# Placement of the weight, bias and zero-fill loads in the sync engine's queue, with the zero fill of the gram operand split by buffer

A Trainium2 kernel in raw Bass, reviewed for correctness before it was run.

## The reference

~~~python
import numpy as np
import jax
import jax.numpy as jnp
def _softmax(x, axis=-1):
    return jax.nn.softmax(x, axis=axis)
def _gelu(x):
    return jax.nn.gelu(x, approximate=True)
def _silu(x):
    return jax.nn.silu(x)
def _sigmoid(x):
    return jax.nn.sigmoid(x)
def _layernorm(x, axis=-1, eps=1e-05):
    m = jnp.mean(x, axis=axis, keepdims=True)
    v = jnp.var(x, axis=axis, keepdims=True)
    return (x - m) / jnp.sqrt(v + eps)
def _scatter_add(tgt, idx, src, axis=0):
    return tgt.at[idx].add(src)
def _segment_sum(src, seg, n):
    return jax.ops.segment_sum(src, seg, n)
kernel_name = 'mk_dlrm_tower_d1_rec_r8_426d9d'
def setup_inputs(seed: int=0):
    np.random.seed(seed)
    _w = jnp.asarray
    def _rec_inputs():
        import jax
        import jax.numpy as jnp
        _tk = jax.random.key(seed)
        dense_ctx = jax.random.normal(jax.random.fold_in(_tk, 190), (512, 16), jnp.float32)
        ids = jnp.stack([jax.random.randint(jax.random.fold_in(_tk, 200 + f), (512,), 0, v, jnp.int32) for f, v in enumerate([125000, 1250, 125000, 1250, 12500, 1000, 1000, 1000, 125000, 1250, 12500, 12500, 1250, 1250, 1000, 12500, 1250, 12500, 1000, 1000, 1250, 1000, 1250, 1250, 1250, 1250, 12500, 1000, 12500, 1250, 1250, 1000, 1000, 1250, 1250, 1250, 1000, 1250, 1000])], axis=1)
        tbl_0 = 0.05 * jax.random.normal(jax.random.fold_in(_tk, 500 + 0), (125000, 64), jnp.float32)
        tbl_1 = 0.05 * jax.random.normal(jax.random.fold_in(_tk, 500 + 1), (1250, 64), jnp.float32)
        tbl_2 = 0.05 * jax.random.normal(jax.random.fold_in(_tk, 500 + 2), (125000, 64), jnp.float32)
        tbl_3 = 0.05 * jax.random.normal(jax.random.fold_in(_tk, 500 + 3), (1250, 64), jnp.float32)
        tbl_4 = 0.05 * jax.random.normal(jax.random.fold_in(_tk, 500 + 4), (12500, 64), jnp.float32)
        tbl_5 = 0.05 * jax.random.normal(jax.random.fold_in(_tk, 500 + 5), (1000, 64), jnp.float32)
        tbl_6 = 0.05 * jax.random.normal(jax.random.fold_in(_tk, 500 + 6), (1000, 64), jnp.float32)
        tbl_7 = 0.05 * jax.random.normal(jax.random.fold_in(_tk, 500 + 7), (1000, 64), jnp.float32)
        tbl_8 = 0.05 * jax.random.normal(jax.random.fold_in(_tk, 500 + 8), (125000, 64), jnp.float32)
        tbl_9 = 0.05 * jax.random.normal(jax.random.fold_in(_tk, 500 + 9), (1250, 64), jnp.float32)
        tbl_10 = 0.05 * jax.random.normal(jax.random.fold_in(_tk, 500 + 10), (12500, 64), jnp.float32)
        tbl_11 = 0.05 * jax.random.normal(jax.random.fold_in(_tk, 500 + 11), (12500, 64), jnp.float32)
        tbl_12 = 0.05 * jax.random.normal(jax.random.fold_in(_tk, 500 + 12), (1250, 64), jnp.float32)
        tbl_13 = 0.05 * jax.random.normal(jax.random.fold_in(_tk, 500 + 13), (1250, 64), jnp.float32)
        tbl_14 = 0.05 * jax.random.normal(jax.random.fold_in(_tk, 500 + 14), (1000, 64), jnp.float32)
        tbl_15 = 0.05 * jax.random.normal(jax.random.fold_in(_tk, 500 + 15), (12500, 64), jnp.float32)
        tbl_16 = 0.05 * jax.random.normal(jax.random.fold_in(_tk, 500 + 16), (1250, 64), jnp.float32)
        tbl_17 = 0.05 * jax.random.normal(jax.random.fold_in(_tk, 500 + 17), (12500, 64), jnp.float32)
        tbl_18 = 0.05 * jax.random.normal(jax.random.fold_in(_tk, 500 + 18), (1000, 64), jnp.float32)
        tbl_19 = 0.05 * jax.random.normal(jax.random.fold_in(_tk, 500 + 19), (1000, 64), jnp.float32)
        tbl_20 = 0.05 * jax.random.normal(jax.random.fold_in(_tk, 500 + 20), (1250, 64), jnp.float32)
        tbl_21 = 0.05 * jax.random.normal(jax.random.fold_in(_tk, 500 + 21), (1000, 64), jnp.float32)
        tbl_22 = 0.05 * jax.random.normal(jax.random.fold_in(_tk, 500 + 22), (1250, 64), jnp.float32)
        tbl_23 = 0.05 * jax.random.normal(jax.random.fold_in(_tk, 500 + 23), (1250, 64), jnp.float32)
        tbl_24 = 0.05 * jax.random.normal(jax.random.fold_in(_tk, 500 + 24), (1250, 64), jnp.float32)
        tbl_25 = 0.05 * jax.random.normal(jax.random.fold_in(_tk, 500 + 25), (1250, 64), jnp.float32)
        tbl_26 = 0.05 * jax.random.normal(jax.random.fold_in(_tk, 500 + 26), (12500, 64), jnp.float32)
        tbl_27 = 0.05 * jax.random.normal(jax.random.fold_in(_tk, 500 + 27), (1000, 64), jnp.float32)
        tbl_28 = 0.05 * jax.random.normal(jax.random.fold_in(_tk, 500 + 28), (12500, 64), jnp.float32)
        tbl_29 = 0.05 * jax.random.normal(jax.random.fold_in(_tk, 500 + 29), (1250, 64), jnp.float32)
        tbl_30 = 0.05 * jax.random.normal(jax.random.fold_in(_tk, 500 + 30), (1250, 64), jnp.float32)
        tbl_31 = 0.05 * jax.random.normal(jax.random.fold_in(_tk, 500 + 31), (1000, 64), jnp.float32)
        tbl_32 = 0.05 * jax.random.normal(jax.random.fold_in(_tk, 500 + 32), (1000, 64), jnp.float32)
        tbl_33 = 0.05 * jax.random.normal(jax.random.fold_in(_tk, 500 + 33), (1250, 64), jnp.float32)
        tbl_34 = 0.05 * jax.random.normal(jax.random.fold_in(_tk, 500 + 34), (1250, 64), jnp.float32)
        tbl_35 = 0.05 * jax.random.normal(jax.random.fold_in(_tk, 500 + 35), (1250, 64), jnp.float32)
        tbl_36 = 0.05 * jax.random.normal(jax.random.fold_in(_tk, 500 + 36), (1000, 64), jnp.float32)
        tbl_37 = 0.05 * jax.random.normal(jax.random.fold_in(_tk, 500 + 37), (1250, 64), jnp.float32)
        tbl_38 = 0.05 * jax.random.normal(jax.random.fold_in(_tk, 500 + 38), (1000, 64), jnp.float32)
        _rk = jax.random.fold_in(_tk, 7)
        W_top1 = 0.0363456 * jax.random.normal(jax.random.fold_in(_tk, 801), (757, 512), jnp.float32)
        W_top2 = 0.0441942 * jax.random.normal(jax.random.fold_in(_tk, 802), (512, 256), jnp.float32)
        W_top3 = 0.0625 * jax.random.normal(jax.random.fold_in(_tk, 803), (256, 1), jnp.float32)
        b_top1 = jnp.zeros((512,), jnp.float32)
        b_top2 = jnp.zeros((256,), jnp.float32)
        return (dense_ctx, ids, tbl_0, tbl_1, tbl_2, tbl_3, tbl_4, tbl_5, tbl_6, tbl_7, tbl_8, tbl_9, tbl_10, tbl_11, tbl_12, tbl_13, tbl_14, tbl_15, tbl_16, tbl_17, tbl_18, tbl_19, tbl_20, tbl_21, tbl_22, tbl_23, tbl_24, tbl_25, tbl_26, tbl_27, tbl_28, tbl_29, tbl_30, tbl_31, tbl_32, tbl_33, tbl_34, tbl_35, tbl_36, tbl_37, tbl_38, W_top1, b_top1, W_top2, b_top2, W_top3)
    dense_ctx, ids, tbl_0, tbl_1, tbl_2, tbl_3, tbl_4, tbl_5, tbl_6, tbl_7, tbl_8, tbl_9, tbl_10, tbl_11, tbl_12, tbl_13, tbl_14, tbl_15, tbl_16, tbl_17, tbl_18, tbl_19, tbl_20, tbl_21, tbl_22, tbl_23, tbl_24, tbl_25, tbl_26, tbl_27, tbl_28, tbl_29, tbl_30, tbl_31, tbl_32, tbl_33, tbl_34, tbl_35, tbl_36, tbl_37, tbl_38, W_top1, b_top1, W_top2, b_top2, W_top3 = _rec_inputs()
    def _L0_rec_setup():
        import jax, jax.numpy as jnp
        import numpy as np
        B, F_FIELDS, D = (2048, 39, 64)
        key = jax.random.key(seed)
        x = jax.random.normal(key, (B, F_FIELDS, D), dtype=jnp.float32)
        return {'x': x}
    _L0_rec_all = _L0_rec_setup()
    _L0_rec_in = {k: v for k, v in _L0_rec_all.items() if k in ()}
    del _L0_rec_all
    return {'dense_ctx': dense_ctx, 'ids': ids, 'tbl_0': tbl_0, 'tbl_1': tbl_1, 'tbl_2': tbl_2, 'tbl_3': tbl_3, 'tbl_4': tbl_4, 'tbl_5': tbl_5, 'tbl_6': tbl_6, 'tbl_7': tbl_7, 'tbl_8': tbl_8, 'tbl_9': tbl_9, 'tbl_10': tbl_10, 'tbl_11': tbl_11, 'tbl_12': tbl_12, 'tbl_13': tbl_13, 'tbl_14': tbl_14, 'tbl_15': tbl_15, 'tbl_16': tbl_16, 'tbl_17': tbl_17, 'tbl_18': tbl_18, 'tbl_19': tbl_19, 'tbl_20': tbl_20, 'tbl_21': tbl_21, 'tbl_22': tbl_22, 'tbl_23': tbl_23, 'tbl_24': tbl_24, 'tbl_25': tbl_25, 'tbl_26': tbl_26, 'tbl_27': tbl_27, 'tbl_28': tbl_28, 'tbl_29': tbl_29, 'tbl_30': tbl_30, 'tbl_31': tbl_31, 'tbl_32': tbl_32, 'tbl_33': tbl_33, 'tbl_34': tbl_34, 'tbl_35': tbl_35, 'tbl_36': tbl_36, 'tbl_37': tbl_37, 'tbl_38': tbl_38, 'W_top1': W_top1, 'b_top1': b_top1, 'W_top2': W_top2, 'b_top2': b_top2, 'W_top3': W_top3}
def reference(dense_ctx, ids, tbl_0, tbl_1, tbl_2, tbl_3, tbl_4, tbl_5, tbl_6, tbl_7, tbl_8, tbl_9, tbl_10, tbl_11, tbl_12, tbl_13, tbl_14, tbl_15, tbl_16, tbl_17, tbl_18, tbl_19, tbl_20, tbl_21, tbl_22, tbl_23, tbl_24, tbl_25, tbl_26, tbl_27, tbl_28, tbl_29, tbl_30, tbl_31, tbl_32, tbl_33, tbl_34, tbl_35, tbl_36, tbl_37, tbl_38, W_top1, b_top1, W_top2, b_top2, W_top3):
    import jax
    import jax.numpy as jnp
    def _L0_rec_ref(x):
        import jax, jax.numpy as jnp
        import numpy as np
        B, F_FIELDS, D = (2048, 39, 64)
        F = x.shape[1]
        gram = jnp.einsum('bfd,bgd->bfg', x, x)
        row, col = jnp.triu_indices(F, k=1)
        return gram[:, row, col]
    e = jnp.stack([tbl_0[ids[:, 0]], tbl_1[ids[:, 1]], tbl_2[ids[:, 2]], tbl_3[ids[:, 3]], tbl_4[ids[:, 4]], tbl_5[ids[:, 5]], tbl_6[ids[:, 6]], tbl_7[ids[:, 7]], tbl_8[ids[:, 8]], tbl_9[ids[:, 9]], tbl_10[ids[:, 10]], tbl_11[ids[:, 11]], tbl_12[ids[:, 12]], tbl_13[ids[:, 13]], tbl_14[ids[:, 14]], tbl_15[ids[:, 15]], tbl_16[ids[:, 16]], tbl_17[ids[:, 17]], tbl_18[ids[:, 18]], tbl_19[ids[:, 19]], tbl_20[ids[:, 20]], tbl_21[ids[:, 21]], tbl_22[ids[:, 22]], tbl_23[ids[:, 23]], tbl_24[ids[:, 24]], tbl_25[ids[:, 25]], tbl_26[ids[:, 26]], tbl_27[ids[:, 27]], tbl_28[ids[:, 28]], tbl_29[ids[:, 29]], tbl_30[ids[:, 30]], tbl_31[ids[:, 31]], tbl_32[ids[:, 32]], tbl_33[ids[:, 33]], tbl_34[ids[:, 34]], tbl_35[ids[:, 35]], tbl_36[ids[:, 36]], tbl_37[ids[:, 37]], tbl_38[ids[:, 38]]], axis=1)
    z = _L0_rec_ref(e)
    z = z.reshape(z.shape[0], -1)
    h = jnp.concatenate([z, dense_ctx], axis=1)
    h = jnp.maximum(h @ W_top1 + b_top1, 0.0)
    h = jnp.maximum(h @ W_top2 + b_top2, 0.0)
    y = h @ W_top3
    return y
_drawn_inputs = setup_inputs
def setup_inputs(seed=0):
    import zlib
    import numpy as np
    out = dict(_drawn_inputs(seed))
    spreads = {'b_top1': (0.0, 0.1), 'b_top2': (0.0, 0.1)}
    factors = {'tbl_0': 2.712, 'tbl_29': 2.686}
    for name, (base, spread) in spreads.items():
        noise = np.random.default_rng([zlib.crc32(name.encode()), seed]).standard_normal(out[name].shape)
        drawn = base * np.exp(spread * noise) if base else spread * noise
        out[name] = jnp.asarray(drawn.astype(out[name].dtype))
    for name, factor in factors.items():
        out[name] = (out[name] * factor).astype(out[name].dtype)
    return out
~~~

## The kernel before

This version passed the check below.

~~~python
import concourse.bass as bass
from concourse import mybir
from contextlib import ExitStack
FIELDS = 39
DIM = 64
BATCH = 512
TILE = 128
TILES = BATCH // TILE
PAIRS = TILE // 2
GW = 2 * FIELDS
PER_BANK = 512 // GW
GRAM_BATCHES = -(-PAIRS // PER_BANK)
GRAM_BANKS = 3
GROUP = 8
GROUPS = -(-FIELDS // GROUP)
DENSE = 16
H1, H2 = 512, 256
M1, M2 = H1 // 128, H2 // 128
TP = 125
ROWS_OF = [125000, 1250, 125000, 1250, 12500, 1000, 1000, 1000, 125000, 1250, 12500, 12500, 1250,
           1250, 1000, 12500, 1250, 12500, 1000, 1000, 1250, 1000, 1250, 1250, 1250, 1250,
           12500, 1000, 12500, 1250, 1250, 1000, 1000, 1250, 1250, 1250, 1000, 1250, 1000]
GATHER_FIELDS = 25
_small_first = sorted(range(FIELDS), key=lambda f: (ROWS_OF[f], f))
ONE_HOT = _small_first[:FIELDS - GATHER_FIELDS]
GATHERED = [f for f in range(FIELDS) if f not in ONE_HOT]
ORDER = GATHERED + ONE_HOT
FIRST_HOT = len(GATHERED)
GATHER_GROUPS = -(-FIRST_HOT // GROUP)
KC = [ROWS_OF[f] // TP for f in ONE_HOT]
KC_MAX = max(KC)
KC_KINDS = sorted(set(KC))
assert all(ROWS_OF[f] % TP == 0 for f in ONE_HOT)
PARTS = 3
PARTS_W = PARTS * DIM
IDS_LOT = 3
CHUNKS = 7
BLOCKS = []
_at, _g = 0, FIELDS - 1
while _g > 0:
    _n = min(CHUNKS, _g)
    BLOCKS.append((_at, _g, _g - _n + 1, _n))
    _at, _g = _at + _g, _g - _n
DENSE_ROWS = 8
DENSE_AT = 128 - DENSE_ROWS
DENSE_CHUNK = BLOCKS[-1][3]
PAD_AT = 96
REPACKS = 2 * len(BLOCKS)
assert BLOCKS[-1][0] >= DENSE_AT and BLOCKS[-1][0] + BLOCKS[-1][1] <= 128
def zt_rows():
    rows = [[-1] * CHUNKS for _ in range(128)]
    for at, _, g0, n in BLOCKS:
        for c in range(n):
            for f in range(g0 + c):
                a, b = sorted((ORDER[f], ORDER[g0 + c]))
                rows[at + f][c] = a * FIELDS - a * (a + 1) // 2 + (b - a - 1)
    z = FIELDS * (FIELDS - 1) // 2
    for c in range(DENSE // DENSE_ROWS):
        for r in range(DENSE_ROWS):
            rows[DENSE_AT + r][DENSE_CHUNK + c] = z + c * DENSE_ROWS + r
    return rows
HOTS = len(ONE_HOT)
def hots(first, last):
    return [("hot", s) for s in range(first, last + 1)]
STEPS = (hots(0, 1) + [("turn", 0, 0)] + hots(2, 2) + [("turn", 0, 1)] + hots(3, 4) + [("turn", 0, 2)]
         + hots(5, 7) + [("turn", 1, 0), ("turn", 0, 3)] + hots(8, 9) + [("turn", 1, 1)]
         + hots(10, 12) + [("turn", 1, 2), ("turn", 1, 3)] + hots(13, HOTS - 1)
         + [("turn", 0, 4), ("turn", 1, 4), ("gram", 0), ("turn", 2, 4), ("turn", 2, 0), ("gram", 1), ("l1", 0)]
         + [("turn", 2, 1), ("l2", 0), ("turn", 2, 2), ("l3", 0), ("turn", 2, 3), ("gram", 2), ("l1", 1)]
         + [("turn", 3, 4), ("l2", 1), ("turn", 3, 0), ("l3", 1), ("turn", 3, 1), ("l1", 2)]
         + [("turn", 3, 2), ("turn", 3, 3), ("gram", 3), ("l2", 2), ("l3", 2), ("l1", 3), ("l2", 3), ("l3", 3)])
TURNS = [step[1:] for step in STEPS if step[0] == "turn"]
assert sorted(TURNS) == [(t, k) for t in range(TILES) for k in range(GROUPS)]
assert [s[1] for s in STEPS if s[0] == "hot"] == list(range(HOTS))
def group_slots(k):
    return range(GROUP * k, min(GROUP * k + GROUP, FIELDS))
def gathered_slots(k):
    return range(GROUP * k, min(GROUP * k + GROUP, FIRST_HOT))
def evens_on_dve(t):
    return t >= 2
def even_count(n):
    return sum(evens_on_dve(t) == evens_on_dve(TURNS[n][0]) for t, _ in TURNS[:n + 1])
def last_turn(t):
    return max(n for n, turn in enumerate(TURNS) if turn[0] == t)
def gram_count(e, n):
    return (n + 1 - e) // 2
def batch_pairs(q):
    return range(PER_BANK * q, min(PER_BANK * q + PER_BANK, PAIRS))
def dlrm_kernel(nc, tables, ids, ids_hot, denseT, w1, b1, w2, b2, w3, eye, zeros, out):
    f32, i32 = mybir.dt.float32, mybir.dt.int32
    bf16, f16 = mybir.dt.bfloat16, mybir.dt.float16
    ACT = mybir.ActivationFunctionType
    ALU = mybir.AluOpType
    with ExitStack() as ctx:
        def sb(name, shape, dt=f32):
            return ctx.enter_context(nc.sbuf_tensor(name, shape, dt))
        def pb(name):
            return ctx.enter_context(nc.psum_tensor(name, [128, 512], f32))
        def sem(name):
            return ctx.enter_context(nc.semaphore(name))
        idx = sb("idx", [128, TILES * FIRST_HOT], i32)
        ident = sb("ident", [128, 128])
        emb = sb("emb", [128, TILES, FIELDS * DIM])
        embT = sb("embT", [128, 2, TILE * FIELDS])
        grams = sb("grams", [GW, 2, GW, PAIRS])
        zT = sb("zT", [128, 2, CHUNKS, TILE])
        w1_sb = sb("w1_sb", [128, CHUNKS, H1])
        w2_sb = sb("w2_sb", [128, M1, H2])
        w3_sb = sb("w3_sb", [128, M2])
        b1_sb = sb("b1_sb", [128, M1])
        b2_sb = sb("b2_sb", [128, M2])
        h1 = sb("h1", [128, M1, TILE])
        h2 = sb("h2", [128, M2, TILE])
        y = sb("y", [1, BATCH])
        ids_all = sb("ids_all", [TP, 2, IDS_LOT, BATCH], i32)
        first_row = sb("first_row", [TP, len(KC_KINDS), 2])
        chunk_of = sb("chunk_of", [TP, 2, 2, BATCH], f16)
        hot = sb("hot", [TP, 2, KC_MAX, BATCH], bf16)
        parts = sb("parts", [TP, PARTS, KC_MAX, PARTS, DIM])
        upper = parts[:, :, :, :, :].bitcast(bf16).rearrange("p i k a (d two) -> p i k a d two", two=2)
        upper_row = parts[:, :, :, :, :].bitcast(bf16).rearrange("p i k a (d two) -> p i k (a d) two", two=2)
        turn_ps = [pb(f"turn_ps{i}") for i in range(2)]
        gram_ps = [pb(f"gram_ps{i}") for i in range(GRAM_BANKS)]
        wide_ps = [pb(f"wide_ps{i}") for i in range(2)]
        head_ps = pb("head_ps")
        h2_ps = head_ps[:, 0:M2 * TILE]
        y_ps = head_ps[0:1, M2 * TILE:(M2 + 1) * TILE]
        ids_in = sem("ids_in")
        ids_lot_in = [sem(f"ids_lot_in{i}") for i in range(-(-HOTS // IDS_LOT))]
        ident_in = sem("ident_in")
        w1_in = sem("w1_in")
        small_in = sem("small_in")
        table_in = [sem(f"table_in{i}") for i in range(PARTS)]
        zt_cleared = sem("zt_cleared")
        first_row_made = sem("first_row_made")
        chunk_of_made = sem("chunk_of_made")
        second_made = sem("second_made")
        zeros_in = sem("zeros_in")
        parts_made = sem("parts_made")
        hot_made = sem("hot_made")
        hot_done = sem("hot_done")
        hot_out = sem("hot_out")
        dense_in = [sem(f"dense_in{i}") for i in range(2)]
        gathered = [[sem(f"gathered{t}_{k}") for k in range(GATHER_GROUPS)] for t in range(TILES)]
        turned = sem("turned")
        even_out = {True: sem("even_out_dve"), False: sem("even_out_act")}
        odd_out = sem("odd_out")
        gram_done = sem("gram_done")
        gram_out = [sem("gram_out_dve"), sem("gram_out_act")]
        repacked = [sem(f"repacked{i}") for i in range(2)]
        repacked_by_pool = sem("repacked_by_pool")
        l1_done = sem("l1_done")
        h1_out = sem("h1_out")
        l2_done = sem("l2_done")
        h2_out = sem("h2_out")
        l3_done = sem("l3_done")
        y_out = sem("y_out")
        stored = sem("stored")
        block = ctx.enter_context(nc.Block())
        def repack(eng, t, s, done):
            if t >= 2:
                eng.wait_ge(l1_done, 2 * (t - 1))
            for e in range(2):
                eng.wait_ge(gram_out[e], gram_count(e, GRAM_BATCHES * (t + 1)))
            for at, rows, g0, n in BLOCKS:
                src = grams[FIELDS * s:FIELDS * s + rows, t % 2, FIELDS * s + g0:FIELDS * s + g0 + n, :]
                eng.dma_start(zT[at:at + rows, t % 2, 0:n, PAIRS * s:PAIRS * (s + 1)], src).then_inc(done, 16)
        @block.sync
        def _(sp):
            def load_table(s):
                if s >= PARTS:
                    sp.wait_ge(hot_done, 2 * (s - PARTS + 1))
                sp.dma_start(parts[:, s % PARTS, 0:KC[s], 0, :],
                             tables[ONE_HOT[s]].rearrange("(p k) d -> p k d", k=KC[s])).then_inc(table_in[s % PARTS], 16)
            def load_ids_lot(n):
                lot = slice(IDS_LOT * n, min(IDS_LOT * n + IDS_LOT, HOTS))
                count = lot.stop - lot.start
                if n >= 2:
                    sp.wait_ge(chunk_of_made, IDS_LOT * (n - 1))
                src = ids_hot[lot, :].rearrange("(o s) b -> o (s b)", o=1).to_broadcast([TP, count * BATCH])
                sp.dma_start(ids_all[:, n % 2, 0:count, :].rearrange("p s b -> p (s b)"), src).then_inc(ids_lot_in[n], 16)
            sp.dma_start(idx[:, :], ids).then_inc(ids_in, 16)
            load_table(0)
            load_ids_lot(0)
            sp.dma_start(ident[:, :], eye).then_inc(ident_in, 16)
            load_table(1)
            load_ids_lot(1)
            load_table(2)
            sp.dma_start(w1_sb[:, :, :], w1.rearrange("p (c n) -> p c n", c=CHUNKS)).then_inc(w1_in, 16)
            sp.dma_start(w2_sb[:, :, :], w2.rearrange("(k p) n -> p k n", p=128)).then_inc(small_in, 16)
            with nc.allow_non_contiguous_dma(reason="a few hundred words"):
                sp.dma_start(w3_sb[:, :], w3.rearrange("(k p) o -> p (k o)", p=128)).then_inc(small_in, 16)
                sp.dma_start(b1_sb[:, :], b1.rearrange("(k p) -> p k", p=128)).then_inc(small_in, 16)
                sp.dma_start(b2_sb[:, :], b2.rearrange("(k p) -> p k", p=128)).then_inc(small_in, 16)
            sp.dma_start(embT[DIM:128, :, :].rearrange("p i n -> p (i n)"),
                         zeros.rearrange("(o n) -> o n", o=1).to_broadcast([128 - DIM, 2 * TILE * FIELDS])).then_inc(zeros_in, 16)
            for s in range(PARTS, HOTS):
                if s % IDS_LOT == IDS_LOT - 1 and IDS_LOT < s < HOTS - 1:
                    load_ids_lot((s + 1) // IDS_LOT)
                load_table(s)
            sp.wait_ge(zt_cleared, 1)
            for t in range(TILES):
                i = t % 2
                if t >= 2:
                    sp.wait_ge(l1_done, 2 * (t - 1))
                for c in range(DENSE // DENSE_ROWS):
                    sp.dma_start(zT[DENSE_AT:128, i, DENSE_CHUNK + c, :],
                                 denseT[DENSE_ROWS * c:DENSE_ROWS * (c + 1), TILE * t:TILE * (t + 1)])\
                      .then_inc(dense_in[i], 16)
                repack(sp, t, 0, repacked[i])
                if t < TILES - 1:
                    repack(sp, t, 1, repacked[i])
            sp.wait_ge(y_out, TILES)
            sp.dma_start(out.rearrange("b o -> o b"), y[:, :]).then_inc(stored, 16)
            sp.wait_ge(stored, 16)
        @block.gpsimd
        def _(pool):
            for i, kc in enumerate(KC_KINDS):
                ins = pool.iota(first_row[:, i, :], [[-(kc // 2), 2]], base=0, channel_multiplier=-kc,
                                allow_small_or_imprecise_dtypes=True)
            ins.then_inc(first_row_made, 1)
            pool.wait_ge(ids_in, 16)
            for t in range(TILES):
                for k in range(GATHER_GROUPS):
                    for f in gathered_slots(k):
                        at = t * FIRST_HOT + f
                        pool.indirect_dma_start(
                            out=emb[:, t, DIM * f:DIM * (f + 1)], out_offset=None, in_=tables[ORDER[f]],
                            in_offset=bass.IndirectOffsetOnAxis(ap=idx[:, at:at + 1], axis=0),
                        ).then_inc(gathered[t][k], 16)
            pool.wait_ge(zt_cleared, 1)
            repack(pool, TILES - 1, 1, repacked_by_pool)
        def take_turned(copy, eng, t, k, odd, done):
            n = TURNS.index((t, k))
            slots = [f for f in group_slots(k) if f % 2 == odd]
            if t >= 2:
                eng.wait_ge(gram_done, GRAM_BATCHES * (t - 1))
            eng.wait_ge(turned, n + 1)
            src = turn_ps[n % 2][DIM * odd:DIM * odd + DIM, 0:TILE * len(slots)]
            dst = embT[0:DIM, t % 2, :].rearrange("d (b f) -> d f b", f=FIELDS)[:, slots[0]:slots[-1] + 1:2, :]
            copy(dst, src.rearrange("d (f b) -> d f b", b=TILE)).then_inc(done, 1)
        def take_grams(copy, eng, t, e):
            if t >= 2:
                eng.wait_ge(repacked[t % 2], 16 * REPACKS * (t // 2))
            for q in range(GRAM_BATCHES):
                n = GRAM_BATCHES * t + q
                if n % 2 != e:
                    continue
                pr = batch_pairs(q)
                eng.wait_ge(gram_done, n + 1)
                src = gram_ps[n % GRAM_BANKS][0:GW, 0:GW * len(pr)].rearrange("r (j n) -> r n j", n=GW)
                copy(grams[:, t % 2, :, pr[0]:pr[-1] + 1], src).then_inc(gram_out[e], 1)
        @block.vector
        def _(dve):
            def prepare_hot(s):
                i, kc = s % PARTS, KC[s]
                dve.wait_ge(table_in[i], 16 * (s // PARTS + 1))
                nc.vector.tensor_tensor(parts[:, i, 0:kc, 1, :], parts[:, i, 0:kc, 0, :], upper[:, i, 0:kc, 0, :, 1],
                                        ALU.subtract).then_inc(second_made, 1)
                dve.wait_ge(chunk_of_made, s + 1)
                if s >= 2:
                    dve.wait_ge(hot_done, 2 * (s - 1))
                for k in range(kc // 2):
                    ins = nc.vector.tensor_scalar(hot[:, s % 2, k:kc:kc // 2, :], chunk_of[:, s % 2, :, :],
                                                  float(k), None, ALU.is_equal)
                ins.then_inc(hot_made, 1)
                dve.wait_ge(second_made, s + 1)
                nc.vector.tensor_tensor(parts[:, i, 0:kc, 2, :], parts[:, i, 0:kc, 1, :], upper[:, i, 0:kc, 1, :, 1],
                                        ALU.subtract).then_inc(parts_made, 1)
            def sum_hot(s):
                slot = FIRST_HOT + s
                for half in range(2):
                    dve.wait_ge(hot_done, 2 * s + half + 1)
                    src = wide_ps[half][:, 0:2 * PARTS_W].rearrange("b (t a d) -> b t d a", t=2, a=PARTS)
                    nc.vector.tensor_reduce(emb[:, 2 * half:2 * half + 2, DIM * slot:DIM * (slot + 1)], src,
                                            op=ALU.add, axis=mybir.AxisListType.X).then_inc(hot_out, 1)
            for step in STEPS:
                if step[0] == "hot":
                    prepare_hot(step[1])
                    if step[1] == 0:
                        nc.vector.memset(zT[PAD_AT:128, :, :, :], 0.0).then_inc(zt_cleared, 1)
                    if step[1] >= 1:
                        sum_hot(step[1] - 1)
                    if step[1] == HOTS - 1:
                        sum_hot(step[1])
                elif step[0] == "turn" and evens_on_dve(step[1]):
                    take_turned(nc.vector.tensor_copy, dve, step[1], step[2], 0, even_out[True])
                elif step[0] == "gram":
                    take_grams(nc.vector.tensor_copy, dve, step[1], 0)
        @block.scalar
        def _(act):
            def copy(dst, src):
                return nc.scalar.activation(dst, src, ACT.Copy)
            def place_ids(s):
                kind = KC_KINDS.index(KC[s])
                if s == 0:
                    act.wait_ge(first_row_made, 1)
                if s % IDS_LOT == 0:
                    act.wait_ge(ids_lot_in[s // IDS_LOT], 16)
                if s >= 2:
                    act.wait_ge(hot_made, s - 1)
                for half in range(2):
                    ins = nc.scalar.activation(chunk_of[:, s % 2, half, :], ids_all[:, s // IDS_LOT % 2, s % IDS_LOT, :],
                                               ACT.Identity, bias=first_row[:, kind, half:half + 1])
                ins.then_inc(chunk_of_made, 1)
            def take_l1(t):
                if t == 0:
                    act.wait_ge(small_in, 16 * 4)
                else:
                    act.wait_ge(l2_done, t)
                for half in range(2):
                    act.wait_ge(l1_done, 2 * t + half + 1)
                    for m in (2 * half, 2 * half + 1):
                        ins = nc.scalar.activation(h1[:, m, :], wide_ps[half][:, TILE * (m % 2):TILE * (m % 2) + TILE],
                                                   ACT.Relu, bias=b1_sb[:, m:m + 1])
                    ins.then_inc(h1_out, 1)
            def take_l2(t):
                act.wait_ge(l2_done, t + 1)
                if t >= 1:
                    act.wait_ge(l3_done, t)
                for m in range(M2):
                    ins = nc.scalar.activation(h2[:, m, :], h2_ps[:, TILE * m:TILE * m + TILE],
                                               ACT.Relu, bias=b2_sb[:, m:m + 1])
                ins.then_inc(h2_out, 1)
            def take_l3(t):
                act.wait_ge(l3_done, t + 1)
                copy(y[:, TILE * t:TILE * (t + 1)], y_ps).then_inc(y_out, 1)
            place_ids(0)
            for step in STEPS:
                if step[0] == "hot":
                    if step[1] + 1 < HOTS:
                        place_ids(step[1] + 1)
                elif step[0] == "turn":
                    t, k = step[1:]
                    if not evens_on_dve(t):
                        take_turned(copy, act, t, k, 0, even_out[False])
                    take_turned(copy, act, t, k, 1, odd_out)
                elif step[0] == "gram":
                    take_grams(copy, act, step[1], 1)
                elif step[0] == "l1":
                    take_l1(step[1])
                elif step[0] == "l2":
                    take_l2(step[1])
                else:
                    take_l3(step[1])
        @block.tensor
        def _(pe):
            def look_up(s):
                i, kc = s % PARTS, KC[s]
                pe.wait_ge(hot_made, s + 1)
                pe.wait_ge(parts_made, s + 1)
                for t in range(TILES):
                    if s >= 1 and t % 2 == 0:
                        pe.wait_ge(hot_out, 2 * (s - 1) + t // 2 + 1)
                    for k in range(kc):
                        ins = nc.tensor.matmul(wide_ps[t // 2][:, PARTS_W * (t % 2):PARTS_W * (t % 2 + 1)],
                                               hot[:, s % 2, k, TILE * t:TILE * (t + 1)], upper_row[:, i, k, :, 1],
                                               start=(k == 0), stop=(k == kc - 1))
                    if t % 2:
                        ins.then_inc(hot_done, 1)
            def turn(t, k):
                n = TURNS.index((t, k))
                slots = group_slots(k)
                if slots[0] < FIRST_HOT:
                    pe.wait_ge(gathered[t][k], 16 * len(gathered_slots(k)))
                if slots[-1] >= FIRST_HOT:
                    pe.wait_ge(hot_out, 2 * (slots[-1] - FIRST_HOT) + t // 2 + 1)
                if n >= 2:
                    pe.wait_ge(even_out[evens_on_dve(TURNS[n - 2][0])], even_count(n - 2))
                    pe.wait_ge(odd_out, n - 1)
                for j, f in enumerate(slots[::2]):
                    w = DIM * min(2, FIELDS - f)
                    ins = nc.tensor.transpose(turn_ps[n % 2][0:w, TILE * j:TILE * (j + 1)],
                                              emb[:, t, DIM * f:DIM * f + w], ident[:, :])
                ins.then_inc(turned, 1)
            def gram(t):
                n = last_turn(t)
                pe.wait_ge(even_out[evens_on_dve(t)], even_count(n))
                pe.wait_ge(odd_out, n + 1)
                if t == 0:
                    pe.wait_ge(zeros_in, 16)
                for q in range(GRAM_BATCHES):
                    n = GRAM_BATCHES * t + q
                    if n >= GRAM_BANKS:
                        last = n - GRAM_BANKS
                        pe.wait_ge(gram_out[last % 2], gram_count(last % 2, last + 1))
                    for c, j in enumerate(batch_pairs(q)):
                        pair = embT[:, t % 2, GW * j:GW * (j + 1)]
                        ins = nc.tensor.matmul(gram_ps[n % GRAM_BANKS][0:GW, GW * c:GW * (c + 1)], pair, pair,
                                               start=True, stop=True)
                    ins.then_inc(gram_done, 1)
            def layer1(t):
                i = t % 2
                if t == 0:
                    pe.wait_ge(w1_in, 16)
                    pe.wait_ge(small_in, 16 * 4)
                    pe.wait_ge(hot_out, 2 * HOTS)
                pe.wait_ge(dense_in[i], 16 * (DENSE // DENSE_ROWS) * (t // 2 + 1))
                if t < TILES - 1:
                    pe.wait_ge(repacked[i], 16 * REPACKS * (t // 2 + 1))
                else:
                    pe.wait_ge(repacked[i], 16 * (REPACKS * (t // 2) + len(BLOCKS)))
                    pe.wait_ge(repacked_by_pool, 16 * len(BLOCKS))
                for half in range(2):
                    if t >= 1:
                        pe.wait_ge(h1_out, 2 * (t - 1) + half + 1)
                    for m in (2 * half, 2 * half + 1):
                        for c in range(CHUNKS):
                            ins = nc.tensor.matmul(wide_ps[half][:, TILE * (m % 2):TILE * (m % 2) + TILE],
                                                   w1_sb[:, c, 128 * m:128 * (m + 1)], zT[:, i, c, :],
                                                   start=(c == 0), stop=(c == CHUNKS - 1))
                    ins.then_inc(l1_done, 1)
            def layer2(t):
                if t >= 1:
                    pe.wait_ge(y_out, t)
                pe.wait_ge(h1_out, 2 * (t + 1))
                for m in range(M2):
                    for k in range(M1):
                        ins = nc.tensor.matmul(h2_ps[:, TILE * m:TILE * m + TILE],
                                               w2_sb[:, k, 128 * m:128 * (m + 1)], h1[:, k, :],
                                               start=(k == 0), stop=(k == M1 - 1))
                ins.then_inc(l2_done, 1)
            def layer3(t):
                pe.wait_ge(h2_out, t + 1)
                for k in range(M2):
                    ins = nc.tensor.matmul(y_ps, w3_sb[:, k:k + 1], h2[:, k, :],
                                           start=(k == 0), stop=(k == M2 - 1))
                ins.then_inc(l3_done, 1)
            pe.wait_ge(ident_in, 16)
            for step in STEPS:
                if step[0] == "hot":
                    look_up(step[1])
                elif step[0] == "turn":
                    turn(step[1], step[2])
                elif step[0] == "gram":
                    gram(step[1])
                elif step[0] == "l1":
                    layer1(step[1])
                elif step[0] == "l2":
                    layer2(step[1])
                else:
                    layer3(step[1])
def kernel(**inputs):
    import numpy as np
    import concourse.bacc as bacc
    from concourse.bass_utils import run_bass_kernel_spmd as run
    nc = bacc.Bacc("TRN2", target_bir_lowering=False, num_devices=1)
    arrays = {}
    def dram(name, a):
        a = np.ascontiguousarray(a)
        arrays[name] = a
        return nc.dram_tensor(name, a.shape, mybir.dt.from_np(a.dtype), kind="ExternalInput").ap()
    tables = [dram(f"tbl_{f}", np.asarray(inputs[f"tbl_{f}"])) for f in range(FIELDS)]
    ids = np.asarray(inputs["ids"]).reshape(TILES, 2, PAIRS, FIELDS).transpose(0, 2, 1, 3).reshape(BATCH, FIELDS)
    w1 = np.asarray(inputs["W_top1"])
    w1_rows = np.concatenate([w1, np.zeros((1, H1), w1.dtype)])[np.array(zt_rows())]
    args = dict(
        ids=dram("ids", ids[:, GATHERED].reshape(TILES, TILE, FIRST_HOT).transpose(1, 0, 2).reshape(TILE, -1)),
        ids_hot=dram("ids_hot", ids[:, ONE_HOT].T),
        denseT=dram("denseT", np.asarray(inputs["dense_ctx"]).T),
        w1=dram("w1", w1_rows.reshape(128, CHUNKS * H1)),
        b1=dram("b1", np.asarray(inputs["b_top1"])),
        w2=dram("w2", np.asarray(inputs["W_top2"])),
        b2=dram("b2", np.asarray(inputs["b_top2"])),
        w3=dram("w3", np.asarray(inputs["W_top3"])),
        eye=dram("eye", np.eye(128, dtype=np.float32)),
        zeros=dram("zeros", np.zeros(2 * TILE * FIELDS, np.float32)),
    )
    out = nc.dram_tensor("out_y", (BATCH, 1), mybir.dt.float32, kind="ExternalOutput").ap()
    dlrm_kernel(nc, tables, out=out, **args)
    r = run(nc, [arrays], core_ids=[0])
    return r.results[0]["out_y"]
~~~

## The change

The first weights and the zero fill of `embT` are not needed until the lookups are over, so issuing them at the start only delays the table and id loads that the one-hot pipeline waits for. The change spreads them through the loop of table loads: the zero fill as one DMA per `embT` buffer after tables 4 and 6, `w1` after table 8, and `w2`, `w3` and the biases after table 9. The DRAM source of zeros shrinks to one buffer's length, and the first gram waits for both fills.

~~~diff
--- before.py
+++ after.py
@@ -68,8 +68,9 @@
          + [("turn", 0, 4), ("turn", 1, 4), ("gram", 0), ("turn", 2, 4), ("turn", 2, 0), ("gram", 1), ("l1", 0)]
          + [("turn", 2, 1), ("l2", 0), ("turn", 2, 2), ("l3", 0), ("turn", 2, 3), ("gram", 2), ("l1", 1)]
          + [("turn", 3, 4), ("l2", 1), ("turn", 3, 0), ("l3", 1), ("turn", 3, 1), ("l1", 2)]
          + [("turn", 3, 2), ("turn", 3, 3), ("gram", 3), ("l2", 2), ("l3", 2), ("l1", 3), ("l2", 3), ("l3", 3)])
+ZERO_AFTER, W1_AFTER, W2_AFTER = (4, 6), 8, 9
 TURNS = [step[1:] for step in STEPS if step[0] == "turn"]
 assert sorted(TURNS) == [(t, k) for t in range(TILES) for k in range(GROUPS)]
 assert [s[1] for s in STEPS if s[0] == "hot"] == list(range(HOTS))
 def group_slots(k):
@@ -185,20 +186,24 @@
             sp.dma_start(ident[:, :], eye).then_inc(ident_in, 16)
             load_table(1)
             load_ids_lot(1)
             load_table(2)
-            sp.dma_start(w1_sb[:, :, :], w1.rearrange("p (c n) -> p c n", c=CHUNKS)).then_inc(w1_in, 16)
-            sp.dma_start(w2_sb[:, :, :], w2.rearrange("(k p) n -> p k n", p=128)).then_inc(small_in, 16)
-            with nc.allow_non_contiguous_dma(reason="a few hundred words"):
-                sp.dma_start(w3_sb[:, :], w3.rearrange("(k p) o -> p (k o)", p=128)).then_inc(small_in, 16)
-                sp.dma_start(b1_sb[:, :], b1.rearrange("(k p) -> p k", p=128)).then_inc(small_in, 16)
-                sp.dma_start(b2_sb[:, :], b2.rearrange("(k p) -> p k", p=128)).then_inc(small_in, 16)
-            sp.dma_start(embT[DIM:128, :, :].rearrange("p i n -> p (i n)"),
-                         zeros.rearrange("(o n) -> o n", o=1).to_broadcast([128 - DIM, 2 * TILE * FIELDS])).then_inc(zeros_in, 16)
             for s in range(PARTS, HOTS):
                 if s % IDS_LOT == IDS_LOT - 1 and IDS_LOT < s < HOTS - 1:
                     load_ids_lot((s + 1) // IDS_LOT)
                 load_table(s)
+                if s in ZERO_AFTER:
+                    i = ZERO_AFTER.index(s)
+                    sp.dma_start(embT[DIM:128, i, :],
+                                 zeros.rearrange("(o n) -> o n", o=1).to_broadcast([128 - DIM, TILE * FIELDS])).then_inc(zeros_in, 16)
+                if s == W1_AFTER:
+                    sp.dma_start(w1_sb[:, :, :], w1.rearrange("p (c n) -> p c n", c=CHUNKS)).then_inc(w1_in, 16)
+                if s == W2_AFTER:
+                    sp.dma_start(w2_sb[:, :, :], w2.rearrange("(k p) n -> p k n", p=128)).then_inc(small_in, 16)
+                    with nc.allow_non_contiguous_dma(reason="a few hundred words"):
+                        sp.dma_start(w3_sb[:, :], w3.rearrange("(k p) o -> p (k o)", p=128)).then_inc(small_in, 16)
+                        sp.dma_start(b1_sb[:, :], b1.rearrange("(k p) -> p k", p=128)).then_inc(small_in, 16)
+                        sp.dma_start(b2_sb[:, :], b2.rearrange("(k p) -> p k", p=128)).then_inc(small_in, 16)
             sp.wait_ge(zt_cleared, 1)
             for t in range(TILES):
                 i = t % 2
                 if t >= 2:
@@ -377,9 +382,9 @@
                 n = last_turn(t)
                 pe.wait_ge(even_out[evens_on_dve(t)], even_count(n))
                 pe.wait_ge(odd_out, n + 1)
                 if t == 0:
-                    pe.wait_ge(zeros_in, 16)
+                    pe.wait_ge(zeros_in, 32)
                 for q in range(GRAM_BATCHES):
                     n = GRAM_BATCHES * t + q
                     if n >= GRAM_BANKS:
                         last = n - GRAM_BANKS
@@ -463,9 +468,9 @@
         w2=dram("w2", np.asarray(inputs["W_top2"])),
         b2=dram("b2", np.asarray(inputs["b_top2"])),
         w3=dram("w3", np.asarray(inputs["W_top3"])),
         eye=dram("eye", np.eye(128, dtype=np.float32)),
-        zeros=dram("zeros", np.zeros(2 * TILE * FIELDS, np.float32)),
+        zeros=dram("zeros", np.zeros(TILE * FIELDS, np.float32)),
     )
     out = nc.dram_tensor("out_y", (BATCH, 1), mybir.dt.float32, kind="ExternalOutput").ap()
     dlrm_kernel(nc, tables, out=out, **args)
     r = run(nc, [arrays], core_ids=[0])
~~~

## The check

The check is the build for the chip, then a run in the instruction-level simulator with its race detector on. The run must end, and the outputs must be finite and agree with the reference within bounds. The ways it can end:

A. it passes
B. a data race: two accesses to the same memory (SBUF, PSUM or DRAM) that nothing orders, a PSUM bank conflict among them
C. a semaphore race: a wait that different increments can meet, or an increment or clear that is not ordered with a wait and can change what the wait sees
D. deadlock or hang: instructions wait on each other for ever, whether the build finds the cycle, the simulator stops, or the run times out
E. NaN or inf turns up in an output or on the way
F. wrong values: finite, but they differ from the reference by more than the check allows
G. a read of memory that was never written or still holds another tile's data, or an access out of bounds
H. the build refuses the kernel: no space, an operand or instruction that the hardware rules do not allow, or a check of the builder such as low-precision accumulation
I. the chip stops the program with an error

## The review, before the run

**Does each moved DMA still run exactly once?** `GATHER_FIELDS` is 25, so `HOTS` is 14 and the loop is `for s in range(PARTS, HOTS)`, which gives s = 3 to 13. `ZERO_AFTER = (4, 6)`, `W1_AFTER = 8` and `W2_AFTER = 9` all lie inside it, so each branch is taken once per listed value. Totals are `zeros_in` 32, `w1_in` 16 and `small_in` 64.

**`embT` rows 64 to 127.** The only writers are the two fills, `embT[DIM:128, i, :]` with i = 0 and 1. `take_turned` writes only `embT[0:DIM, ...]`, so later tiles never disturb the zeros and one fill per buffer is enough. The reader is `gram`, which takes all 128 partitions in `pair = embT[:, t % 2, GW * j:GW * (j + 1)]`. At t = 0 PE waits `pe.wait_ge(zeros_in, 32)`, which covers both buffers. `gram(1)` is later in PE's own order, so buffer 1 is covered too.

**Two DMAs on one semaphore.** The Trainium skill's page "DMA: Bandwidth & Descriptors" warns that an intermediate count can be met by a mixture of two DMAs in flight. Here 32 is the full total of both, and there is no wait at 16 left anywhere, so only completion of both can meet it. The same holds for `small_in`, waited at `16 * 4` by ACT in `take_l1(0)` and by PE in `layer1(0)`.

**Weights.** `w1_sb` is read only in `layer1`, after `pe.wait_ge(w1_in, 16)`. `w2_sb` and `w3_sb` are read by PE after its `small_in` wait at t = 0. `b1_sb` and `b2_sb` are read by ACT after its own wait. None of these relied on the old position in the queue. None of the destinations is used earlier for something else, so the late writes meet no older reader.

**Deadlock, the place that deserves the least trust.** The moved loads now stand behind waits on `hot_done`.
- `load_table(s)` waits for `2 * (s - PARTS + 1)`: 4 at s = 4, 8 at s = 6, 12 at s = 8, 14 at s = 9. Those need lookups 0 to 1, 0 to 3, 0 to 5 and 0 to 6.
- The hot steps need tables, id lots, `hot_out` and the intermixed turns of tiles 0 and 1. The turns need `gathered`, `ident_in`, `even_out`, `odd_out` and `hot_out`. None waits for `zeros_in`, `w1_in` or `small_in`.
- The first waits on the moved semaphores are in `gram(0)` and `l1(0)`, which follow hot step 13 in `STEPS` on every engine.
- Id lots 2, 3 and 4 still load at s = 5, 8 and 11, before the same table as before. Sync's first wait on gram output, in `repack`, comes after the whole loop.

The added DMAs can delay a table load, but they add no wait to the sync queue. No cycle appears.

**Shapes and bounds.** The destination is [64, 4992]. The source is 4992 floats viewed as [1, 4992] and broadcast to `[128 - DIM, TILE * FIELDS]`, which is [64, 4992]. The DRAM array is now `np.zeros(TILE * FIELDS)`, the same length, so there is no overrun. Each row is contiguous, so descriptors are few.

**Names.** The new local `i` in the sync function is reassigned in the tile loop. `load_table` and `load_ids_lot` do not read it.

**Found unchanged and safe.** SBUF and PSUM allocation is the same. `parts` reuse is still guarded by `hot_done`, and `ids_all` reuse by `chunk_of_made`. PE accumulation groups and the bf16 splitting are untouched, so the numerics are the same. The dense and repack loads still follow `zt_cleared`.

Chances: A 96%, B 1%, C 0.5%, D 1%, E 0.3%, F 0.3%, G 0.3%, H 0.5%, I 0.1%.

Forecast: A

## The result

The version passed the check.

## Which parts matter

Each of these was run through the same check:

- the change without its part at lines 189 to 196 (from `sp.dma_start(w1_sb[:, :, :], w1.rearrange("p (c n) -> p c n", c=CHUNKS`) of the kernel before: was refused by the build ("AssertionError: Failed to broadcast [[4992, 1], [1, 4992]] to [64, 9984] /   line 483, in kernel: dlrm_kernel(nc, tables, out=out, **args) /   line 169, in dlrm_kernel: @block.sync")
- the change without its part at lines 201 to 201 (from `sp.wait_ge(zt_cleared, 1)`) of the kernel before: deadlocked ("DeadlockException: Deadlock detected! / simulate(): machine quiescent with 51 timeline(s) still parked — deadlock: /   core 0 I-1557: parked on DeviceAcquire { device: Engine { engine: PE, component: WAIT_STAGE }, role: OTHER, parts: DeviceParts { mask: 65535, mode: 0 } }")
- the change without its part at lines 381 to 381 (from `pe.wait_ge(zeros_in, 16)`) of the kernel before: failed with a semaphore race ("SemaphoreRace: PE (I-1564) waits for semaphore $116 zeros_in >= 16, which can be met by SP (I-63) (incremented it to 16) and also by SP (I-70) (incremented it to 32): on hardware the wait may pass after either.")

## Why

The change alters when some loads are issued and splits the zero fill in two. The check passed, and each run with a part left out failed in its own way.

**The zero fill and its count.** Sync writes `embT[DIM:128, i, :]` after tables 4 and 6. PE reads all 128 partitions in `gram`, and `pe.wait_ge(zeros_in, 32)` at t = 0 orders the two. Each fill adds 16, so 32 is the sum of both and nothing smaller can meet the wait.

The run that kept `pe.wait_ge(zeros_in, 16)` shows the slip. The tool reported that `zeros_in >= 16` "can be met by SP (I-63) (incremented it to 16) and also by SP (I-70) (incremented it to 32)".

The two numbers fit the queue. After the fill at s = 4, sync issues a wait and a DMA for id lot 2, a wait and a DMA for table 5, and a wait and a DMA for table 6, then the second fill. That is seven instructions later.

`gram(1)` reads buffer 1 and has no `zeros_in` wait of its own. It follows `gram(0)` on the same engine, whose wait already covers both fills.

**Zeros against turned data.** The fills are now issued among the lookup steps, where turns of tiles 0 and 1 also write `embT`. `take_turned` writes `embT[0:DIM, ...]` and the fills write rows from `DIM` up, so the partitions are disjoint. The race detector accepted this.

**Length of the source.** The fill now broadcasts `TILE * FIELDS` = 4992 floats to [64, 4992], and the DRAM array has the same length. The run that kept the old block in sync beside the shortened array was refused: "Failed to broadcast [[4992, 1], [1, 4992]] to [64, 9984]". The opposite slip, an array left at its old length with the new fills, was not run.

**Loads behind waits.** The moved DMAs stand behind `hot_done` waits in `load_table`: 4 at s = 4, 8 at s = 6, 12 at s = 8 and 14 at s = 9. Those need lookups 0–1, 0–3, 0–5 and 0–6. The `chunk_of_made` waits of `load_ids_lot` at s = 5 and s = 8 need only ACT's `place_ids` calls, which run before or within the hot steps.

In `STEPS`, the hot steps and the turns mixed with them come before `("gram", 0)` and `("l1", 0)`. Only those two steps first wait on `zeros_in`, `w1_in` or `small_in`. So none of these waits in sync needs work that stands behind a moved load.

The run without the new lines in the loop shows the other end. PE reaches `gram(0)` before `layer1(0)`. The increments it waits for should come from sync's loop, which then had none, and the machine stopped with a deadlock. The printed line names I-1557 at PE's WAIT_STAGE, not a semaphore. The `zeros_in` wait is I-1564 in the race report, and exactly seven DMAs are missing here, so that wait is the likely one.

Moving the fills below the tile loop's first `repack` would close a cycle. `repack` waits on `gram_out`, which needs `gram`, which needs the zeros. This was not run.

**Weights.** `w1_in` stays at 16 from one DMA, and `small_in` reaches 64 from four, waited as `16 * 4` by ACT and PE. These sums are unchanged.

The runs do not settle whether the lookups start sooner, since no timing is shown. Nor does any run test other values of `W1_AFTER` or `W2_AFTER`.

## On a chip

The pass gives no timing, so whether the later loads speed up the lookups on a chip rests on nothing shown. On the shared `zeros_in`, the Trainium skill's page "DMA: Bandwidth & Descriptors" says that increments from two DMAs in flight can mix; the code waits for their full sum, which no partial mixture of the two can reach.

## The review in hindsight

The forecast was right. The step that decided it was the treatment of `zeros_in`: "Here 32 is the full total of both, and there is no wait at 16 left anywhere, so only completion of both can meet it." The run that kept the wait at 16 failed with exactly the semaphore race that this step rules out.

The deadlock argument was also carried to its end. The review turned the `hot_done` waits into lookups and then checked that no hot step or mixed-in turn waits on a moved semaphore. The passing run agrees with it.

The bounds line compared the new source length with the new destination, and the refused build shows that a fill of the old length cannot take the shortened source.

One remark, that descriptors are few because rows are contiguous, was not counted out and no run tests it; nothing in the forecast rested on it.

## What to carry to other kernels

When one DMA is split into several on the same semaphore, check every wait on it against the new total: the run left at 16 was reported as a semaphore race.
When a load is moved behind waits in an issuing engine's queue, list the work those waits need and check that none of it comes after the first reader of the moved load.
When a broadcast source is resized, change every use of it in the same edit; a fill left at the old length was refused by the build.
